# A change to a kernel

A Trainium2 kernel in raw Bass. Each change is traced through the code before it is run; then its result is given, and at the end why.

## The inputs

From the reference program:

~~~python
kernel_name = 'mk_rec_standalone_d1_rec_r8_b08e5a'
~~~

The reference program's inputs, by name, type and shape:

~~~text
r_dense_inputs: float32 [2048, 13]
r_sparse_inputs: int32 [2048, 26]
L0_rec_tables: float32 [26, 12500, 32]
L0_rec_w_z: float32 [26, 32, 256]
L0_rec_w_p: float32 [26, 26, 256]
L0_rec_l_b: float32 [256]
L0_rec_W1: float32 [269, 128]
L0_rec_b1: float32 [128]
L0_rec_Wf: float32 [128, 1]
L0_rec_bf: float32 [1]
~~~

## The kernel

This version passes the check below.

~~~python
from contextlib import ExitStack
import concourse.bass as bass
from concourse import mybir
F32 = mybir.dt.float32
I32 = mybir.dt.int32
U32 = mybir.dt.uint32
ALU = mybir.AluOpType
ACT = mybir.ActivationFunctionType
AX = mybir.AxisListType
P = 128
Q = 32
BANK = 512
DMA = 16
def pnn_kernel(nc, dense, sparse, tables, w_z, w_low, w_high, l_b, W1, b1, Wf, bf, out):
    BATCH, NF = sparse.shape
    ND = dense.shape[1]
    _, VOCAB, E = tables.shape
    NP, H = w_low.shape
    H1 = W1.shape[1]
    TILES = BATCH // P
    PER = P // E
    CH = (NF + PER - 1) // PER
    LAST = NF - PER * (CH - 1)
    HALVES = H // P
    QUADS = P // Q
    GROUPS = [(0, 4), (4, CH)]
    FIRST_TILES = 2
    BLOCKS = 3
    PB = NP // BLOCKS
    SUMS = [(0, 11), (11, 16), (16, 20), (20, 23), (23, NF)]
    assert E == Q and PER == QUADS and BATCH % P == 0 and ND <= Q and H1 == P
    assert NP == NF * (NF + 1) // 2 and PB * BLOCKS == NP and PB <= P and NF * E <= 2 * BANK
    table_rows = tables.rearrange("f v e -> (f v) e")
    def pairs_before(g):
        return g * (g + 1) // 2
    def chunk_rows(j):
        return E * (LAST if j == CH - 1 else PER)
    def group_fields(g):
        first, end = GROUPS[g]
        return PER * first, min(PER * end, NF)
    def group_of(f):
        return next(g for g in range(len(GROUPS)) if f < group_fields(g)[1])
    with ExitStack() as ctx:
        def sb(name, shape, dt=F32):
            return ctx.enter_context(nc.sbuf_tensor(name, shape, dt))
        def ps(name, shape):
            return ctx.enter_context(nc.psum_tensor(name, shape, F32))
        def sem(name):
            return ctx.enter_context(nc.semaphore(name))
        raw = sb("raw", [P, TILES, NF], I32)
        wrap = sb("wrap", [P, TILES, NF])
        bounded = sb("bounded", [P, TILES, NF])
        field_start = sb("field_start", [P, NF], I32)
        which = sb("which", [P, TILES, NF], U32)
        ident = sb("ident", [P, P])
        dense_in = sb("dense_in", [P, TILES, Q])
        dense_T = sb("dense_T", [ND, TILES, P])
        wz = sb("wz", [P, CH, H])
        w_pair = sb("w_pair", [PB, BLOCKS, H])
        w_back = sb("w_back", [PB, BLOCKS, H])
        w1 = sb("w1", [P, HALVES, H1])
        w1_dense = sb("w1_dense", [ND, H1])
        wf = sb("wf", [H1, 1])
        lb_col = sb("lb_col", [P, HALVES])
        b1_col = sb("b1_col", [H1, 1])
        bf_one = sb("bf_one", [1, 1])
        rows = sb("rows", [P, TILES, NF * E])
        field_rows = sb("field_rows", [P, CH, P])
        prod = sb("prod", [P, NP, E])
        pairs = sb("pairs", [P, 2, NP])
        pair_rows = sb("pair_rows", [PB, BLOCKS, P])
        hidden0 = sb("hidden0", [P, HALVES, P])
        hidden1 = sb("hidden1", [H1, P])
        scores = sb("scores", [1, BATCH])
        ps_turn = ps("ps_turn", [P, 2, BANK])
        ps_copy = ps("ps_copy", [P, 2, 2 * BANK])
        ps_pair = ps("ps_pair", [P, BANK])
        ps_h = ps("ps_h", [P, BANK])
        h0 = [ps_h[:, h * P:(h + 1) * P] for h in range(HALVES)]
        h1 = ps_h[:, HALVES * P:(HALVES + 1) * P]
        logit = ps_h[0:1, (HALVES + 1) * P:(HALVES + 2) * P]
        raw_in = sem("raw_in")
        rest_in = sem("rest_in")
        dense_loaded = sem("dense_loaded")
        wz_in = sem("wz_in")
        w_pair_in = sem("w_pair_in")
        mlp_in = sem("mlp_in")
        start_made = sem("start_made")
        ident_zero = sem("ident_zero")
        ident_made = sem("ident_made")
        wrap_made = sem("wrap_made")
        bounded_made = sem("bounded_made")
        which_made = sem("which_made")
        dense_zeroed = sem("dense_zeroed")
        w_pair_made = sem("w_pair_made")
        dense_turned = sem("dense_turned")
        dense_made = sem("dense_made")
        landed = [[sem(f"landed_{t}_{g}") for g in range(len(GROUPS))] for t in range(TILES)]
        copied = sem("copied")
        turned = sem("turned")
        laid = sem("laid")
        multiplied = sem("multiplied")
        summed = sem("summed")
        pairs_turned = sem("pairs_turned")
        pairs_laid = sem("pairs_laid")
        h0_summed = sem("h0_summed")
        hidden0_made = sem("hidden0_made")
        h1_summed = sem("h1_summed")
        hidden1_made = sem("hidden1_made")
        logit_made = sem("logit_made")
        scored = sem("scored")
        stored = sem("stored")
        NG = len(GROUPS)
        NS = len(SUMS)
        MLP_LOADS = 6
        block = ctx.enter_context(nc.Block())
        @block.sync
        def _(sp):
            indices = sparse.rearrange("(p t) f -> p t f", t=TILES)
            sp.dma_start(raw[:, 0:FIRST_TILES, :], indices[:, 0:FIRST_TILES, :]).then_inc(raw_in, DMA)
            sp.dma_start(raw[:, FIRST_TILES:, :], indices[:, FIRST_TILES:, :]).then_inc(rest_in, DMA)
            sp.wait_ge(dense_zeroed, 1)
            sp.dma_start(dense_in[:, :, 0:ND], dense.rearrange("(p t) d -> p t d", t=TILES)).then_inc(dense_loaded, DMA)
            wz_rows = w_z.rearrange("f e h -> (f e) h")
            sp.dma_start(wz[:, 0:CH - 1, :], wz_rows[0:(CH - 1) * P, :].rearrange("(j p) h -> p j h", p=P))\
                .then_inc(wz_in, DMA)
            sp.dma_start(wz[0:LAST * E, CH - 1, :], wz_rows[(CH - 1) * P:, :]).then_inc(wz_in, DMA)
            sp.dma_start(w_pair[:, :, :], w_low.rearrange("(c p) h -> p c h", p=PB)).then_inc(w_pair_in, DMA)
            sp.dma_start(w_back[:, :, :], w_high.rearrange("(c p) h -> p c h", p=PB)).then_inc(w_pair_in, DMA)
            sp.dma_start(w1[:, :, :], W1[0:H, :].rearrange("(c p) n -> p c n", p=P)).then_inc(mlp_in, DMA)
            sp.dma_start(w1_dense[:, :], W1[H:H + ND, :]).then_inc(mlp_in, DMA)
            sp.dma_start(wf[:, :], Wf[:, :]).then_inc(mlp_in, DMA)
            with nc.allow_non_contiguous_dma(reason="bias columns, a few hundred values"):
                sp.dma_start(lb_col[:, :], l_b.rearrange("(c p) -> p c", p=P)).then_inc(mlp_in, DMA)
                sp.dma_start(b1_col[:, :], b1.rearrange("(p o) -> p o", o=1)).then_inc(mlp_in, DMA)
            sp.dma_start(bf_one[:, :], bf.rearrange("(p o) -> p o", o=1)).then_inc(mlp_in, DMA)
            sp.wait_ge(scored, TILES)
            sp.dma_start(out.rearrange("b o -> o b"), scores[:, :]).then_inc(stored, DMA)
            sp.wait_ge(stored, DMA)
        @block.gpsimd
        def _(pool):
            nc.gpsimd.iota(field_start[:, :], pattern=[[VOCAB, NF]], base=0, channel_multiplier=0)\
                .then_inc(start_made, 1)
            nc.gpsimd.memset(ident[:, :], 0.0).then_inc(ident_zero, 1)
            pool.wait_ge(ident_zero, 1)
            nc.gpsimd.affine_select(out=ident[:, :], in_=ident[:, :], compare_op=ALU.not_equal, fill=1.0, base=0,
                                    pattern=[[-1, P]], channel_multiplier=1).then_inc(ident_made, 1)
            for t in range(TILES):
                if t == 0:
                    pool.wait_ge(which_made, 1)
                if t == FIRST_TILES:
                    pool.wait_ge(which_made, 2)
                for f in range(NF):
                    nc.gpsimd.indirect_dma_start(
                        rows[:, t, E * f:E * (f + 1)], None, table_rows,
                        bass.IndirectOffsetOnAxis(ap=which[:, t, f:f + 1], axis=0),
                    ).then_inc(landed[t][group_of(f)], DMA)
        @block.vector
        def _(dve):
            def indices(n, first, end):
                part = (slice(None), slice(first, end), slice(None))
                nc.vector.tensor_scalar(wrap[part], raw[part], 0.0, float(VOCAB), ALU.is_lt, ALU.mult)\
                    .then_inc(wrap_made, 1)
                dve.wait_ge(wrap_made, n)
                nc.vector.scalar_tensor_tensor(out=bounded[part], in0=raw[part], scalar=float(VOCAB - 1),
                                               in1=wrap[part], op0=ALU.min, op1=ALU.add).then_inc(bounded_made, 1)
                dve.wait_ge(bounded_made, n)
                starts = field_start[:, :].rearrange("p (o f) -> p o f", o=1).broadcast_to([P, end - first, NF])
                nc.vector.scalar_tensor_tensor(out=which[part], in0=bounded[part], scalar=0.0, in1=starts,
                                               op0=ALU.max, op1=ALU.add).then_inc(which_made, 1)
            def multiply(t, s):
                first, end = SUMS[s]
                for g in range(first, end):
                    own = rows[:, t, E * g:E * (g + 1)].rearrange("p (o e) -> p o e", o=1)
                    ins = nc.vector.tensor_tensor(
                        prod[:, pairs_before(g):pairs_before(g + 1), :],
                        ps_copy[:, t % 2, 0:E * (g + 1)].rearrange("p (f e) -> p f e", e=E),
                        own.broadcast_to([P, g + 1, E]), ALU.mult)
                ins.then_inc(multiplied, 1)
            def add_up(t, s):
                first, end = (pairs_before(g) for g in SUMS[s])
                nc.vector.tensor_reduce(pairs[:, t % 2, first:end], prod[:, first:end, :], AX.X, ALU.add)\
                    .then_inc(summed, 1)
            dve.wait_ge(raw_in, DMA)
            dve.wait_ge(start_made, 1)
            indices(1, 0, FIRST_TILES)
            nc.vector.memset(dense_in[:, :, :], 0.0).then_inc(dense_zeroed, 1)
            dve.wait_ge(rest_in, DMA)
            indices(2, FIRST_TILES, TILES)
            dve.wait_ge(dense_turned, 1)
            for u in range(QUADS):
                ins = nc.vector.tensor_scalar(dense_T[:, u:TILES:QUADS, :],
                                              ps_turn[Q * u:Q * u + ND, 0, :].rearrange("d (g b) -> d g b", b=P),
                                              0.0, None, ALU.max)
            ins.then_inc(dense_made, 1)
            dve.wait_ge(w_pair_in, 2 * DMA)
            nc.vector.tensor_tensor(w_pair[:, :, :], w_pair[:, :, :], w_back[:, :, :], ALU.add).then_inc(w_pair_made, 1)
            for t in range(TILES):
                if t >= 2:
                    dve.wait_ge(pairs_turned, t - 1)
                for s in range(NS + 1):
                    if s < NS:
                        dve.wait_ge(copied, NG * t + group_of(SUMS[s][1] - 1) + 1)
                        multiply(t, s)
                    if s:
                        dve.wait_ge(multiplied, NS * t + s)
                        add_up(t, s - 1)
        @block.scalar
        def _(act):
            def copy_fields(t):
                if t >= 2:
                    act.wait_ge(multiplied, NS * (t - 1))
                for g in range(NG):
                    first, end = group_fields(g)
                    act.wait_ge(landed[t][g], DMA * (end - first))
                    nc.scalar.copy(ps_copy[:, t % 2, E * first:E * end], rows[:, t, E * first:E * end])\
                        .then_inc(copied, 1)
            def lay(t):
                for g in range(NG):
                    first, end = GROUPS[g]
                    act.wait_ge(turned, NG * t + g + 1)
                    whole = end - 1 if end == CH else end
                    if end == CH:
                        n = chunk_rows(CH - 1)
                        nc.scalar.copy(field_rows[0:n, CH - 1, :],
                                       ps_turn[0:n, g, (CH - 1 - first) * P:(CH - first) * P])
                    nc.scalar.copy(field_rows[:, first:whole, :],
                                   ps_turn[:, g, 0:(whole - first) * P].rearrange("p (j b) -> p j b", b=P))\
                        .then_inc(laid, 1)
            copy_fields(0)
            for t in range(TILES):
                lay(t)
                if t + 1 < TILES:
                    copy_fields(t + 1)
                act.wait_ge(pairs_turned, t + 1)
                nc.scalar.copy(pair_rows[:, :, :], ps_pair[0:PB, 0:BLOCKS * P].rearrange("p (c b) -> p c b", b=P))\
                    .then_inc(pairs_laid, 1)
                if t == 0:
                    act.wait_ge(mlp_in, DMA * MLP_LOADS)
                act.wait_ge(h0_summed, t + 1)
                for h in range(HALVES):
                    ins = nc.scalar.activation(hidden0[:, h, :], h0[h], ACT.Relu, bias=lb_col[:, h:h + 1])
                ins.then_inc(hidden0_made, 1)
                act.wait_ge(h1_summed, t + 1)
                nc.scalar.activation(hidden1[:, :], h1, ACT.Relu, bias=b1_col[:, 0:1]).then_inc(hidden1_made, 1)
                act.wait_ge(logit_made, t + 1)
                nc.scalar.activation(scores[:, :].rearrange("o (b t) -> o t b", t=TILES)[:, t, :], logit, ACT.Sigmoid,
                                     bias=bf_one[:, 0:1]).then_inc(scored, 1)
        @block.tensor
        def _(pe):
            pe.wait_ge(ident_made, 1)
            pe.wait_ge(dense_loaded, DMA)
            for g in range(TILES // QUADS):
                ins = nc.tensor.transpose(ps_turn[:, 0, g * P:(g + 1) * P],
                                          dense_in[:, QUADS * g:QUADS * (g + 1), :].rearrange("p t d -> p (t d)"),
                                          ident[:, :])
            ins.then_inc(dense_turned, 1)
            pe.wait_ge(dense_made, 1)
            def turn(t):
                for g in range(NG):
                    first, end = GROUPS[g]
                    first_field, end_field = group_fields(g)
                    pe.wait_ge(landed[t][g], DMA * (end_field - first_field))
                    for j in range(first, end):
                        n = chunk_rows(j)
                        ins = nc.tensor.transpose(ps_turn[0:n, g, (j - first) * P:(j - first + 1) * P],
                                                  rows[:, t, j * P:j * P + n], ident[:, :])
                    ins.then_inc(turned, 1)
            turn(0)
            for t in range(TILES):
                if t == 0:
                    pe.wait_ge(wz_in, DMA * 2)
                else:
                    pe.wait_ge(scored, t)
                pe.wait_ge(laid, NG * (t + 1))
                for j in range(CH):
                    n = chunk_rows(j)
                    for h in range(HALVES):
                        nc.tensor.matmul(h0[h], wz[0:n, j, h * P:(h + 1) * P], field_rows[0:n, j, :],
                                         start=(j == 0 and h == 0), stop=False, skip_group_check=True)
                pe.wait_ge(summed, NS * (t + 1))
                if t:
                    pe.wait_ge(pairs_laid, t)
                for c in range(BLOCKS):
                    ins = nc.tensor.transpose(ps_pair[0:PB, c * P:(c + 1) * P],
                                              pairs[:, t % 2, c * PB:(c + 1) * PB], ident[:, :])
                ins.then_inc(pairs_turned, 1)
                if t == 0:
                    pe.wait_ge(w_pair_made, 1)
                    pe.wait_ge(mlp_in, DMA * MLP_LOADS)
                pe.wait_ge(pairs_laid, t + 1)
                for c in range(BLOCKS):
                    for h in range(HALVES):
                        ins = nc.tensor.matmul(h0[h], w_pair[:, c, h * P:(h + 1) * P], pair_rows[:, c, :],
                                               start=False, stop=(c == BLOCKS - 1), skip_group_check=True)
                ins.then_inc(h0_summed, 1)
                pe.wait_ge(hidden0_made, t + 1)
                nc.tensor.matmul(h1, w1_dense[:, :], dense_T[:, t, :], start=True, stop=False)
                for h in range(HALVES):
                    ins = nc.tensor.matmul(h1, w1[:, h, :], hidden0[:, h, :], start=False, stop=(h == HALVES - 1))
                ins.then_inc(h1_summed, 1)
                pe.wait_ge(hidden1_made, t + 1)
                nc.tensor.matmul(logit, wf[:, :], hidden1[:, :], start=True, stop=True).then_inc(logit_made, 1)
                if t + 1 < TILES:
                    turn(t + 1)
_INS = ['r_dense_inputs', 'r_sparse_inputs', 'L0_rec_tables', 'L0_rec_w_z', 'w_low', 'w_high', 'L0_rec_l_b',
        'L0_rec_W1', 'L0_rec_b1', 'L0_rec_Wf', 'L0_rec_bf']
def kernel(**inputs):
    import numpy as _np
    import concourse.bacc as _bacc
    from concourse import mybir as _mybir
    from concourse.bass_utils import run_bass_kernel_spmd as _run
    w_p = _np.asarray(inputs['L0_rec_w_p'])
    low = _np.array([(f, g) for g in range(w_p.shape[0]) for f in range(g + 1)])
    w_high = w_p[low[:, 1], low[:, 0]]
    w_high[low[:, 0] == low[:, 1]] = 0
    laid = dict(inputs, w_low=w_p[low[:, 0], low[:, 1]], w_high=w_high)
    nc = _bacc.Bacc("TRN2", target_bir_lowering=False, num_devices=1)
    arrays, args = {}, []
    for name in _INS:
        a = _np.ascontiguousarray(laid[name])
        arrays[f"in_{name}"] = a
        args.append(nc.dram_tensor(f"in_{name}", a.shape, _mybir.dt.from_np(a.dtype), kind="ExternalInput").ap())
    batch = inputs['r_dense_inputs'].shape[0]
    args.append(nc.dram_tensor("out_0", (batch, 1), _mybir.dt.float32, kind="ExternalOutput").ap())
    pnn_kernel(nc, *args)
    r = _run(nc, [arrays], core_ids=[0])
    return r.results[0]["out_0"]
~~~

## The check

Each version is built for the chip and then run in the instruction-level simulator with its race detector on. The run must end, and the outputs must be finite and agree with the reference within bounds. A version can fail by a data race, a semaphore race, a deadlock, NaN or inf, wrong values, a read of memory that it has not written, or a refusal by the build. The simulator fills memory that was never written with NaN and refuses most reads of bytes that still belong to an earlier tile.

## Change 1, to the kernel above

~~~diff
--- before.py
+++ after.py
@@ -11,6 +11,9 @@
 Q = 32
 BANK = 512
 DMA = 16
+UNITS = [(0, 4), (4, 8), (8, 12), (12, 16)] + [(f, f + 1) for f in range(16, 26)]
+STAGES = [(0, 4), (4, 8), (8, 10), (10, 12), (12, 13), (13, 14)] + [(f, f + 1) for f in range(14, 26)]
+PAIRS = 384
 def pnn_kernel(nc, dense, sparse, tables, w_z, w_low, w_high, l_b, W1, b1, Wf, bf, out):
     BATCH, NF = sparse.shape
     ND = dense.shape[1]
@@ -23,23 +26,33 @@
     LAST = NF - PER * (CH - 1)
     HALVES = H // P
     QUADS = P // Q
-    GROUPS = [(0, 4), (4, CH)]
-    FIRST_TILES = 2
-    BLOCKS = 3
-    PB = NP // BLOCKS
-    SUMS = [(0, 11), (11, 16), (16, 20), (20, 23), (23, NF)]
-    assert E == Q and PER == QUADS and BATCH % P == 0 and ND <= Q and H1 == P
-    assert NP == NF * (NF + 1) // 2 and PB * BLOCKS == NP and PB <= P and NF * E <= 2 * BANK
-    table_rows = tables.rearrange("f v e -> (f v) e")
+    K = BANK // P
+    ROUNDS = TILES // K
+    FIRST_TILES = K
+    BLOCKS = NP // P
+    NU = len(UNITS)
+    NS = len(STAGES)
+    MOVES = [tuple(range(j, min(j + 2, CH))) for j in range(0, CH, 2)]
+    NM = len(MOVES)
+    PRODS = 3
     def pairs_before(g):
         return g * (g + 1) // 2
+    def stage_pairs(s):
+        first, end = STAGES[s]
+        return pairs_before(end) - pairs_before(first)
+    def chunk_fields(j):
+        return LAST if j == CH - 1 else PER
     def chunk_rows(j):
-        return E * (LAST if j == CH - 1 else PER)
-    def group_fields(g):
-        first, end = GROUPS[g]
-        return PER * first, min(PER * end, NF)
-    def group_of(f):
-        return next(g for g in range(len(GROUPS)) if f < group_fields(g)[1])
+        return E * chunk_fields(j)
+    def unit_of(f):
+        return next(u for u, (first, end) in enumerate(UNITS) if first <= f < end)
+    def stage_of(f):
+        return next(s for s, (first, end) in enumerate(STAGES) if first <= f < end)
+    NPAIRS = pairs_before(NF)
+    MOST = max(stage_pairs(s) for s in range(NS))
+    assert E == Q and PER == QUADS and BATCH % (P * K) == 0 and ND <= Q and H1 == P
+    assert NPAIRS <= NP == PAIRS and NP % P == 0 and UNITS[-1][1] == STAGES[-1][1] == NF
+    table_rows = tables.rearrange("f v e -> (f v) e")
     with ExitStack() as ctx:
         def sb(name, shape, dt=F32):
             return ctx.enter_context(nc.sbuf_tensor(name, shape, dt))
@@ -56,29 +69,28 @@
         dense_in = sb("dense_in", [P, TILES, Q])
         dense_T = sb("dense_T", [ND, TILES, P])
         wz = sb("wz", [P, CH, H])
-        w_pair = sb("w_pair", [PB, BLOCKS, H])
-        w_back = sb("w_back", [PB, BLOCKS, H])
+        w_pair = sb("w_pair", [P, BLOCKS, H])
+        w_back = sb("w_back", [P, BLOCKS, H])
         w1 = sb("w1", [P, HALVES, H1])
         w1_dense = sb("w1_dense", [ND, H1])
         wf = sb("wf", [H1, 1])
         lb_col = sb("lb_col", [P, HALVES])
         b1_col = sb("b1_col", [H1, 1])
         bf_one = sb("bf_one", [1, 1])
-        rows = sb("rows", [P, TILES, NF * E])
-        field_rows = sb("field_rows", [P, CH, P])
-        prod = sb("prod", [P, NP, E])
-        pairs = sb("pairs", [P, 2, NP])
-        pair_rows = sb("pair_rows", [PB, BLOCKS, P])
-        hidden0 = sb("hidden0", [P, HALVES, P])
-        hidden1 = sb("hidden1", [H1, P])
+        rows = sb("rows", [P, 2, NF, K, E])
+        rows_T = sb("rows_T", [P, 2, 2, PER, K, Q])
+        field_rows = sb("field_rows", [P, CH, K, P])
+        prod = sb("prod", [P, PRODS, K * MOST * E])
+        pairs = sb("pairs", [P, K, NP])
+        pairs_T = sb("pairs_T", [P, 2, K, QUADS, Q])
+        pair_rows = sb("pair_rows", [P, BLOCKS, K, P])
+        hidden0 = sb("hidden0", [P, HALVES, BANK])
+        hidden1 = sb("hidden1", [H1, BANK])
         scores = sb("scores", [1, BATCH])
-        ps_turn = ps("ps_turn", [P, 2, BANK])
-        ps_copy = ps("ps_copy", [P, 2, 2 * BANK])
-        ps_pair = ps("ps_pair", [P, BANK])
-        ps_h = ps("ps_h", [P, BANK])
-        h0 = [ps_h[:, h * P:(h + 1) * P] for h in range(HALVES)]
-        h1 = ps_h[:, HALVES * P:(HALVES + 1) * P]
-        logit = ps_h[0:1, (HALVES + 1) * P:(HALVES + 2) * P]
+        ps_copy = ps("ps_copy", [P, 2, PER, K, E])
+        ps_h0 = ps("ps_h0", [P, 2, HALVES, BANK])
+        ps_h1 = ps("ps_h1", [P, BANK])
+        ps_end = ps("ps_end", [P, BANK])
         raw_in = sem("raw_in")
         rest_in = sem("rest_in")
         dense_loaded = sem("dense_loaded")
@@ -92,27 +104,28 @@
         bounded_made = sem("bounded_made")
         which_made = sem("which_made")
         dense_zeroed = sem("dense_zeroed")
+        pairs_zeroed = sem("pairs_zeroed")
         w_pair_made = sem("w_pair_made")
         dense_turned = sem("dense_turned")
         dense_made = sem("dense_made")
-        landed = [[sem(f"landed_{t}_{g}") for g in range(len(GROUPS))] for t in range(TILES)]
+        landed = [[sem(f"landed_{r}_{u}") for u in range(NU)] for r in range(ROUNDS)]
         copied = sem("copied")
-        turned = sem("turned")
-        laid = sem("laid")
         multiplied = sem("multiplied")
         summed = sem("summed")
+        rows_turned = sem("rows_turned")
+        rows_laid = sem("rows_laid")
         pairs_turned = sem("pairs_turned")
         pairs_laid = sem("pairs_laid")
-        h0_summed = sem("h0_summed")
+        lz_summed = sem("lz_summed")
+        lp_summed = sem("lp_summed")
         hidden0_made = sem("hidden0_made")
         h1_summed = sem("h1_summed")
         hidden1_made = sem("hidden1_made")
         logit_made = sem("logit_made")
         scored = sem("scored")
         stored = sem("stored")
-        NG = len(GROUPS)
-        NS = len(SUMS)
         MLP_LOADS = 6
+        BLOCK_END = [next(g for g in range(NF) if pairs_before(g + 1) >= min(P * (c + 1), NPAIRS)) for c in range(BLOCKS)]
         block = ctx.enter_context(nc.Block())
         @block.sync
         def _(sp):
@@ -125,8 +138,8 @@
             sp.dma_start(wz[:, 0:CH - 1, :], wz_rows[0:(CH - 1) * P, :].rearrange("(j p) h -> p j h", p=P))\
                 .then_inc(wz_in, DMA)
             sp.dma_start(wz[0:LAST * E, CH - 1, :], wz_rows[(CH - 1) * P:, :]).then_inc(wz_in, DMA)
-            sp.dma_start(w_pair[:, :, :], w_low.rearrange("(c p) h -> p c h", p=PB)).then_inc(w_pair_in, DMA)
-            sp.dma_start(w_back[:, :, :], w_high.rearrange("(c p) h -> p c h", p=PB)).then_inc(w_pair_in, DMA)
+            sp.dma_start(w_pair[:, :, :], w_low.rearrange("(c p) h -> p c h", p=P)).then_inc(w_pair_in, DMA)
+            sp.dma_start(w_back[:, :, :], w_high.rearrange("(c p) h -> p c h", p=P)).then_inc(w_pair_in, DMA)
             sp.dma_start(w1[:, :, :], W1[0:H, :].rearrange("(c p) n -> p c n", p=P)).then_inc(mlp_in, DMA)
             sp.dma_start(w1_dense[:, :], W1[H:H + ND, :]).then_inc(mlp_in, DMA)
             sp.dma_start(wf[:, :], Wf[:, :]).then_inc(mlp_in, DMA)
@@ -134,7 +147,7 @@
                 sp.dma_start(lb_col[:, :], l_b.rearrange("(c p) -> p c", p=P)).then_inc(mlp_in, DMA)
                 sp.dma_start(b1_col[:, :], b1.rearrange("(p o) -> p o", o=1)).then_inc(mlp_in, DMA)
             sp.dma_start(bf_one[:, :], bf.rearrange("(p o) -> p o", o=1)).then_inc(mlp_in, DMA)
-            sp.wait_ge(scored, TILES)
+            sp.wait_ge(scored, ROUNDS)
             sp.dma_start(out.rearrange("b o -> o b"), scores[:, :]).then_inc(stored, DMA)
             sp.wait_ge(stored, DMA)
         @block.gpsimd
@@ -145,16 +158,21 @@
             pool.wait_ge(ident_zero, 1)
             nc.gpsimd.affine_select(out=ident[:, :], in_=ident[:, :], compare_op=ALU.not_equal, fill=1.0, base=0,
                                     pattern=[[-1, P]], channel_multiplier=1).then_inc(ident_made, 1)
-            for t in range(TILES):
-                if t == 0:
+            for r in range(ROUNDS):
+                if r == 0:
                     pool.wait_ge(which_made, 1)
-                if t == FIRST_TILES:
+                if r == 1:
                     pool.wait_ge(which_made, 2)
+                if r >= 2:
+                    pool.wait_ge(multiplied, NS * (r - 1))
+                    pool.wait_ge(rows_turned, CH * (r - 1))
                 for f in range(NF):
-                    nc.gpsimd.indirect_dma_start(
-                        rows[:, t, E * f:E * (f + 1)], None, table_rows,
-                        bass.IndirectOffsetOnAxis(ap=which[:, t, f:f + 1], axis=0),
-                    ).then_inc(landed[t][group_of(f)], DMA)
+                    for k in range(K):
+                        t = K * r + k
+                        nc.gpsimd.indirect_dma_start(
+                            rows[:, r % 2, f, k, :], None, table_rows,
+                            bass.IndirectOffsetOnAxis(ap=which[:, t, f:f + 1], axis=0),
+                        ).then_inc(landed[r][unit_of(f)], DMA)
         @block.vector
         def _(dve):
             def indices(n, first, end):
@@ -168,141 +186,210 @@
                 starts = field_start[:, :].rearrange("p (o f) -> p o f", o=1).broadcast_to([P, end - first, NF])
                 nc.vector.scalar_tensor_tensor(out=which[part], in0=bounded[part], scalar=0.0, in1=starts,
                                                op0=ALU.max, op1=ALU.add).then_inc(which_made, 1)
-            def multiply(t, s):
-                first, end = SUMS[s]
+            def products(n, s):
+                first, end = STAGES[s]
+                return prod[:, n % PRODS, 0:K * stage_pairs(s) * E].rearrange("p (k n e) -> p k n e", k=K, e=E)
+            def multiply(r, s):
+                n = NS * r + s
+                first, end = STAGES[s]
+                dve.wait_ge(copied, NU * r + unit_of(end - 1) + 1)
+                if n >= PRODS:
+                    dve.wait_ge(summed, n - PRODS + 1)
                 for g in range(first, end):
-                    own = rows[:, t, E * g:E * (g + 1)].rearrange("p (o e) -> p o e", o=1)
-                    ins = nc.vector.tensor_tensor(
-                        prod[:, pairs_before(g):pairs_before(g + 1), :],
-                        ps_copy[:, t % 2, 0:E * (g + 1)].rearrange("p (f e) -> p f e", e=E),
-                        own.broadcast_to([P, g + 1, E]), ALU.mult)
+                    own = ps_copy[:, (g // PER) % 2, g % PER, :, :].rearrange("p k (o e) -> p k o e", o=1)
+                    at = pairs_before(g) - pairs_before(first)
+                    ins = nc.vector.tensor_tensor(products(n, s)[:, :, at:at + g + 1, :],
+                                                  own.broadcast_to([P, K, g + 1, E]),
+                                                  rows[:, r % 2, 0:g + 1, :, :].rearrange("p f k e -> p k f e"), ALU.mult)
                 ins.then_inc(multiplied, 1)
-            def add_up(t, s):
-                first, end = (pairs_before(g) for g in SUMS[s])
-                nc.vector.tensor_reduce(pairs[:, t % 2, first:end], prod[:, first:end, :], AX.X, ALU.add)\
-                    .then_inc(summed, 1)
+            def add_up(r, s):
+                n = NS * r + s
+                first, end = (pairs_before(g) for g in STAGES[s])
+                dve.wait_ge(multiplied, n + 1)
+                if r and s == 0:
+                    dve.wait_ge(pairs_turned, BLOCKS * r)
+                nc.vector.tensor_reduce(pairs[:, :, first:end], products(n, s), AX.X, ALU.add).then_inc(summed, 1)
+            def turn_rows(r, j):
+                n = chunk_fields(j)
+                m = next(m for m, js in enumerate(MOVES) if j in js)
+                for u in range(unit_of(PER * j), unit_of(PER * j + n - 1) + 1):
+                    first, end = UNITS[u]
+                    dve.wait_ge(landed[r][u], DMA * K * (end - first))
+                if NM * r + m >= 2:
+                    dve.wait_ge(rows_laid, NM * r + m - 1)
+                nc.vector.transpose(rows_T[:, (NM * r + m) % 2, j % 2, 0:n, :, :].rearrange("p f k b -> p (f k b)"),
+                                    rows[:, r % 2, PER * j:PER * j + n, :, :].rearrange("p f k e -> p (f k e)"))\
+                    .then_inc(rows_turned, 1)
+            def turn_pairs(r, c):
+                n = BLOCKS * r + c
+                dve.wait_ge(summed, NS * r + stage_of(BLOCK_END[c]) + 1)
+                if n >= 2:
+                    dve.wait_ge(pairs_laid, n - 1)
+                nc.vector.transpose(pairs_T[:, n % 2, :, :, :].rearrange("p k c b -> p k (c b)"),
+                                    pairs[:, :, P * c:P * (c + 1)]).then_inc(pairs_turned, 1)
             dve.wait_ge(raw_in, DMA)
             dve.wait_ge(start_made, 1)
             indices(1, 0, FIRST_TILES)
             nc.vector.memset(dense_in[:, :, :], 0.0).then_inc(dense_zeroed, 1)
             dve.wait_ge(rest_in, DMA)
             indices(2, FIRST_TILES, TILES)
+            nc.vector.memset(pairs[:, :, NPAIRS:NP], 0.0).then_inc(pairs_zeroed, 1)
+            dve.wait_ge(pairs_zeroed, 1)
             dve.wait_ge(dense_turned, 1)
             for u in range(QUADS):
                 ins = nc.vector.tensor_scalar(dense_T[:, u:TILES:QUADS, :],
-                                              ps_turn[Q * u:Q * u + ND, 0, :].rearrange("d (g b) -> d g b", b=P),
+                                              ps_end[Q * u:Q * u + ND, :].rearrange("d (g b) -> d g b", b=P),
                                               0.0, None, ALU.max)
             ins.then_inc(dense_made, 1)
             dve.wait_ge(w_pair_in, 2 * DMA)
             nc.vector.tensor_tensor(w_pair[:, :, :], w_pair[:, :, :], w_back[:, :, :], ALU.add).then_inc(w_pair_made, 1)
-            for t in range(TILES):
-                if t >= 2:
-                    dve.wait_ge(pairs_turned, t - 1)
+            for r in range(ROUNDS):
                 for s in range(NS + 1):
                     if s < NS:
-                        dve.wait_ge(copied, NG * t + group_of(SUMS[s][1] - 1) + 1)
-                        multiply(t, s)
+                        first, end = STAGES[s]
+                        if end % PER == 0 or end == NF:
+                            turn_rows(r, (end - 1) // PER)
+                        multiply(r, s)
                     if s:
-                        dve.wait_ge(multiplied, NS * t + s)
-                        add_up(t, s - 1)
+                        add_up(r, s - 1)
+                        for c in range(BLOCKS):
+                            if stage_of(BLOCK_END[c]) == s - 1:
+                                turn_pairs(r, c)
         @block.scalar
         def _(act):
-            def copy_fields(t):
-                if t >= 2:
-                    act.wait_ge(multiplied, NS * (t - 1))
-                for g in range(NG):
-                    first, end = group_fields(g)
-                    act.wait_ge(landed[t][g], DMA * (end - first))
-                    nc.scalar.copy(ps_copy[:, t % 2, E * first:E * end], rows[:, t, E * first:E * end])\
-                        .then_inc(copied, 1)
-            def lay(t):
-                for g in range(NG):
-                    first, end = GROUPS[g]
-                    act.wait_ge(turned, NG * t + g + 1)
-                    whole = end - 1 if end == CH else end
-                    if end == CH:
-                        n = chunk_rows(CH - 1)
-                        nc.scalar.copy(field_rows[0:n, CH - 1, :],
-                                       ps_turn[0:n, g, (CH - 1 - first) * P:(CH - first) * P])
-                    nc.scalar.copy(field_rows[:, first:whole, :],
-                                   ps_turn[:, g, 0:(whole - first) * P].rearrange("p (j b) -> p j b", b=P))\
-                        .then_inc(laid, 1)
-            copy_fields(0)
-            for t in range(TILES):
-                lay(t)
-                if t + 1 < TILES:
-                    copy_fields(t + 1)
-                act.wait_ge(pairs_turned, t + 1)
-                nc.scalar.copy(pair_rows[:, :, :], ps_pair[0:PB, 0:BLOCKS * P].rearrange("p (c b) -> p c b", b=P))\
-                    .then_inc(pairs_laid, 1)
-                if t == 0:
+            def copy_fields(r, u):
+                first, end = UNITS[u]
+                j = first // PER
+                if j >= 2:
+                    act.wait_ge(multiplied, NS * r + stage_of(PER * (j - 1) - 1) + 1)
+                elif r:
+                    before = CH - 2 + (CH + j) % 2
+                    act.wait_ge(multiplied, NS * (r - 1) + stage_of(min(PER * (before + 1), NF) - 1) + 1)
+                act.wait_ge(landed[r][u], DMA * K * (end - first))
+                nc.scalar.copy(ps_copy[:, j % 2, first % PER:first % PER + end - first, :, :],
+                               rows[:, r % 2, first:end, :, :]).then_inc(copied, 1)
+            def lay_rows(r, m):
+                js = MOVES[m]
+                act.wait_ge(rows_turned, CH * r + js[-1] + 1)
+                if r:
+                    act.wait_ge(lz_summed, CH * (r - 1) + js[-1] + 1)
+                for u in range(PER):
+                    n = sum(u < chunk_fields(j) for j in js)
+                    for q in range(QUADS):
+                        if n:
+                            ins = nc.scalar.copy(field_rows[Q * u:Q * (u + 1), js[0]:js[0] + n, :, Q * q:Q * (q + 1)],
+                                                 rows_T[Q * q:Q * (q + 1), (NM * r + m) % 2, 0:n, u, :, :])
+                ins.then_inc(rows_laid, 1)
+            def lay_pairs(r, c):
+                n = BLOCKS * r + c
+                act.wait_ge(pairs_turned, n + 1)
+                if r:
+                    act.wait_ge(lp_summed, BLOCKS * (r - 1) + c + 1)
+                for u in range(QUADS):
+                    for q in range(QUADS):
+                        ins = nc.scalar.copy(pair_rows[Q * u:Q * (u + 1), c, :, Q * q:Q * (q + 1)],
+                                             pairs_T[Q * q:Q * (q + 1), n % 2, :, u, :])
+                ins.then_inc(pairs_laid, 1)
+            def make_hidden0(r):
+                if r == 0:
                     act.wait_ge(mlp_in, DMA * MLP_LOADS)
-                act.wait_ge(h0_summed, t + 1)
+                else:
+                    act.wait_ge(h1_summed, r)
+                act.wait_ge(lp_summed, BLOCKS * (r + 1))
                 for h in range(HALVES):
-                    ins = nc.scalar.activation(hidden0[:, h, :], h0[h], ACT.Relu, bias=lb_col[:, h:h + 1])
-                ins.then_inc(hidden0_made, 1)
-                act.wait_ge(h1_summed, t + 1)
-                nc.scalar.activation(hidden1[:, :], h1, ACT.Relu, bias=b1_col[:, 0:1]).then_inc(hidden1_made, 1)
-                act.wait_ge(logit_made, t + 1)
-                nc.scalar.activation(scores[:, :].rearrange("o (b t) -> o t b", t=TILES)[:, t, :], logit, ACT.Sigmoid,
+                    nc.scalar.activation(hidden0[:, h, :], ps_h0[:, r % 2, h, :], ACT.Relu, bias=lb_col[:, h:h + 1])\
+                        .then_inc(hidden0_made, 1)
+            def make_hidden1(r):
+                act.wait_ge(h1_summed, r + 1)
+                if r:
+                    act.wait_ge(logit_made, r)
+                nc.scalar.activation(hidden1[:, :], ps_h1[:, :], ACT.Relu, bias=b1_col[:, 0:1])\
+                    .then_inc(hidden1_made, 1)
+            def make_scores(r):
+                act.wait_ge(logit_made, r + 1)
+                places = scores[:, :].rearrange("o (b t) -> o t b", t=TILES)[:, K * r:K * (r + 1), :]
+                nc.scalar.activation(places, ps_end[0:1, :].rearrange("o (t b) -> o t b", b=P), ACT.Sigmoid,
                                      bias=bf_one[:, 0:1]).then_inc(scored, 1)
+            for r in range(ROUNDS):
+                for u, (first, end) in enumerate(UNITS):
+                    copy_fields(r, u)
+                    if r and first == 4:
+                        make_hidden0(r - 1)
+                    if r and first == 8:
+                        make_hidden1(r - 1)
+                    if r and first == 12:
+                        make_scores(r - 1)
+                    for m, js in enumerate(MOVES):
+                        if end == min(PER * (js[-1] + 1), NF):
+                            lay_rows(r, m)
+                    if first == 18:
+                        lay_pairs(r, 0)
+                    if first == 24:
+                        lay_pairs(r, 1)
+                lay_pairs(r, 2)
+            make_hidden0(ROUNDS - 1)
+            make_hidden1(ROUNDS - 1)
+            make_scores(ROUNDS - 1)
         @block.tensor
         def _(pe):
             pe.wait_ge(ident_made, 1)
             pe.wait_ge(dense_loaded, DMA)
             for g in range(TILES // QUADS):
-                ins = nc.tensor.transpose(ps_turn[:, 0, g * P:(g + 1) * P],
+                ins = nc.tensor.transpose(ps_end[:, g * P:(g + 1) * P],
                                           dense_in[:, QUADS * g:QUADS * (g + 1), :].rearrange("p t d -> p (t d)"),
                                           ident[:, :])
             ins.then_inc(dense_turned, 1)
             pe.wait_ge(dense_made, 1)
-            def turn(t):
-                for g in range(NG):
-                    first, end = GROUPS[g]
-                    first_field, end_field = group_fields(g)
-                    pe.wait_ge(landed[t][g], DMA * (end_field - first_field))
-                    for j in range(first, end):
-                        n = chunk_rows(j)
-                        ins = nc.tensor.transpose(ps_turn[0:n, g, (j - first) * P:(j - first + 1) * P],
-                                                  rows[:, t, j * P:j * P + n], ident[:, :])
-                    ins.then_inc(turned, 1)
-            turn(0)
-            for t in range(TILES):
-                if t == 0:
+            def sum_lz(r, j):
+                if r == 0 and j == 0:
                     pe.wait_ge(wz_in, DMA * 2)
+                if r >= 2 and j == 0:
+                    pe.wait_ge(hidden0_made, HALVES * (r - 1))
+                m = next(m for m, js in enumerate(MOVES) if j in js)
+                pe.wait_ge(rows_laid, NM * r + m + 1)
+                n = chunk_rows(j)
+                for h in range(HALVES):
+                    ins = nc.tensor.matmul(ps_h0[:, r % 2, h, :], wz[0:n, j, h * P:(h + 1) * P],
+                                           field_rows[0:n, j, :, :].rearrange("p t b -> p (t b)"),
+                                           start=(j == 0), stop=False)
+                ins.then_inc(lz_summed, 1)
+            def sum_lp(r, c):
+                if r == 0 and c == 0:
+                    pe.wait_ge(w_pair_made, 1)
+                pe.wait_ge(pairs_laid, BLOCKS * r + c + 1)
+                for h in range(HALVES):
+                    ins = nc.tensor.matmul(ps_h0[:, r % 2, h, :], w_pair[:, c, h * P:(h + 1) * P],
+                                           pair_rows[:, c, :, :].rearrange("p t b -> p (t b)"),
+                                           start=False, stop=(c == BLOCKS - 1))
+                ins.then_inc(lp_summed, 1)
+            def sum_h1(r):
+                if r == 0:
+                    pe.wait_ge(mlp_in, DMA * MLP_LOADS)
                 else:
-                    pe.wait_ge(scored, t)
-                pe.wait_ge(laid, NG * (t + 1))
-                for j in range(CH):
-                    n = chunk_rows(j)
-                    for h in range(HALVES):
-                        nc.tensor.matmul(h0[h], wz[0:n, j, h * P:(h + 1) * P], field_rows[0:n, j, :],
-                                         start=(j == 0 and h == 0), stop=False, skip_group_check=True)
-                pe.wait_ge(summed, NS * (t + 1))
-                if t:
-                    pe.wait_ge(pairs_laid, t)
-                for c in range(BLOCKS):
-                    ins = nc.tensor.transpose(ps_pair[0:PB, c * P:(c + 1) * P],
-                                              pairs[:, t % 2, c * PB:(c + 1) * PB], ident[:, :])
-                ins.then_inc(pairs_turned, 1)
-                if t == 0:
-                    pe.wait_ge(w_pair_made, 1)
-                    pe.wait_ge(mlp_in, DMA * MLP_LOADS)
-                pe.wait_ge(pairs_laid, t + 1)
-                for c in range(BLOCKS):
-                    for h in range(HALVES):
-                        ins = nc.tensor.matmul(h0[h], w_pair[:, c, h * P:(h + 1) * P], pair_rows[:, c, :],
-                                               start=False, stop=(c == BLOCKS - 1), skip_group_check=True)
-                ins.then_inc(h0_summed, 1)
-                pe.wait_ge(hidden0_made, t + 1)
-                nc.tensor.matmul(h1, w1_dense[:, :], dense_T[:, t, :], start=True, stop=False)
+                    pe.wait_ge(hidden1_made, r)
+                nc.tensor.matmul(ps_h1[:, :], w1_dense[:, :],
+                                 dense_T[:, K * r:K * (r + 1), :].rearrange("d t b -> d (t b)"), start=True, stop=False)
                 for h in range(HALVES):
-                    ins = nc.tensor.matmul(h1, w1[:, h, :], hidden0[:, h, :], start=False, stop=(h == HALVES - 1))
+                    pe.wait_ge(hidden0_made, HALVES * r + h + 1)
+                    ins = nc.tensor.matmul(ps_h1[:, :], w1[:, h, :], hidden0[:, h, :], start=False, stop=(h == HALVES - 1))
                 ins.then_inc(h1_summed, 1)
-                pe.wait_ge(hidden1_made, t + 1)
-                nc.tensor.matmul(logit, wf[:, :], hidden1[:, :], start=True, stop=True).then_inc(logit_made, 1)
-                if t + 1 < TILES:
-                    turn(t + 1)
+            def sum_logit(r):
+                pe.wait_ge(hidden1_made, r + 1)
+                if r:
+                    pe.wait_ge(scored, r)
+                nc.tensor.matmul(ps_end[0:1, :], wf[:, :], hidden1[:, :], start=True, stop=True).then_inc(logit_made, 1)
+            for r in range(ROUNDS):
+                if r:
+                    sum_h1(r - 1)
+                for m, js in enumerate(MOVES):
+                    for j in js:
+                        sum_lz(r, j)
+                    if r and m == 0:
+                        sum_logit(r - 1)
+                    if m:
+                        sum_lp(r, m - 1)
+            sum_h1(ROUNDS - 1)
+            sum_logit(ROUNDS - 1)
 _INS = ['r_dense_inputs', 'r_sparse_inputs', 'L0_rec_tables', 'L0_rec_w_z', 'w_low', 'w_high', 'L0_rec_l_b',
         'L0_rec_W1', 'L0_rec_b1', 'L0_rec_Wf', 'L0_rec_bf']
 def kernel(**inputs):
@@ -311,10 +398,14 @@
     from concourse import mybir as _mybir
     from concourse.bass_utils import run_bass_kernel_spmd as _run
     w_p = _np.asarray(inputs['L0_rec_w_p'])
-    low = _np.array([(f, g) for g in range(w_p.shape[0]) for f in range(g + 1)])
-    w_high = w_p[low[:, 1], low[:, 0]]
-    w_high[low[:, 0] == low[:, 1]] = 0
-    laid = dict(inputs, w_low=w_p[low[:, 0], low[:, 1]], w_high=w_high)
+    places = [(f, g) for g in range(w_p.shape[0]) for f in range(g + 1)]
+    w_low = _np.zeros((PAIRS, w_p.shape[2]), w_p.dtype)
+    w_high = _np.zeros_like(w_low)
+    for i, (f, g) in enumerate(places):
+        w_low[i] = w_p[f, g]
+        if f < g:
+            w_high[i] = w_p[g, f]
+    laid = dict(inputs, w_low=w_low, w_high=w_high)
     nc = _bacc.Bacc("TRN2", target_bir_lowering=False, num_devices=1)
     arrays, args = {}, []
     for name in _INS:
~~~

### Trace

1. Hunks in order.
   - New tables UNITS (14), STAGES (18) and PAIRS=384.
   - Derived sizes. The old reading of `ps_turn[..., 0, :]` as four groups of 128 fixes TILES=16, so K=4, ROUNDS=4, CH=7, LAST=2, BLOCKS=3 and MOVES=(0,1),(2,3),(4,5),(6).
   - Buffers: `rows` becomes two slots; `rows_T`, `pairs_T`, three `prod` slots and a new `pairs` appear. PSUM becomes `ps_copy`, `ps_h0`, `ps_h1`, `ps_end`.
   - Semaphores: 4x14 `landed`, plus `rows_turned`, `rows_laid`, `lz_summed`, `lp_summed`.
   - Pool gathers per (r, f, k). DVE multiplies, reduces and transposes. ACT copies and lays. PE runs 512-column matmuls. The host pads the pair weights.

2. Space. PSUM: `ps_copy` 2x4x4x32 = 1024 floats = 2 banks, `ps_h0` 4, `ps_h1` 1, `ps_end` 1, total 8 of 8. In SBUF, `rows` falls from 53,248 to 26,624 B and `prod` from 44,928 to 3x4x26x32x4 = 39,936 B (MOST=26). The new `rows_T` is 8 KiB and `field_rows` grows to 14 KiB. No pressure. Fewer than 100 semaphores of the 256 on the core, of which some are reserved.

3. Are the DVE operands legal? `own` is [k, 0-step f, e], three free dims; `rows` as k f e is also three. One input is in PSUM and one in SBUF, which respects the Trainium skill's rule (PSUM page) of at most one PSUM tensor input. The reduce reads [k, n, 32] into [k, n]. Legal on these counts.

4. Transpose layout. The Trainium skill's VectorE page says the DVE transposes 32x32 blocks independently. So `rows_T[32q+e, f, k, b] = rows[32q+b, f, k, e]`. The ACT copy puts it at `field_rows[32u+e, j, k, 32q+b]`, with field 4j+u, which is the row order of `wz`. For move 3, n is 1 for u=0,1 and 0 for u=2,3, so rows 0..63 are written, and `chunk_rows(6)` is 64. `pairs_T` works alike with 128c+32u+p. Columns 351..383 are zeroed by `nc.vector.memset(pairs[:, :, NPAIRS:NP], 0.0)` and waited on; host weights there are zero too. Whether the builder takes the 3-D pairs pattern is not shown.

5. `rows` reuse. r=2 waits `multiplied` 18 and `rows_turned` 7, so round 0 is fully read by DVE. Round 0's ACT copies precede those multiplies through `copied`. For r=3 the counts are 36 and 14. Closed.

6. `prod` slots: n=3 waits `summed` 1, n=71 waits 69; each is the reduction of n-3. `rows_T`: move M waits `rows_laid` M-1, so M=2 waits 1, M=15 waits 14. `pairs_T`: n=2 waits `pairs_laid` 1. `pairs` stage 0 of round 1 waits `pairs_turned` 3. All protect the slot's former user.

7. Deadlock? In round 0 ACT copies units 0 and 1, then `lay_rows(0,0)` waits 2 turns, issued by DVE at stages 0 and 1, which need only those copies. Move 1 waits 4 turns; j=3 is turned at stage 7 before its multiply, and field 14 needs only unit 3. `lay_pairs(0)` comes after copying field 18; DVE turns block 0 after multiplying field 16. Block 1 (BLOCK_END 22) turns after field 23, already copied. Move 3 needs the turn before field 25. In round 1 ACT runs `make_hidden0(0)` before `lay_rows(1,0)`; it needs `lp_summed` 3, which PE finishes before its round 1. PE then runs `sum_h1(0)`, `sum_lz(1,0..1)`, `sum_logit(0)`, and ACT's order matches. No cycle.

8. Accumulation. Each half of `ps_h0` has its own bank, started only at j=0. Round 2 reuses slot 0 after `hidden0_made` 2, round 3 after 4. `ps_end` is shared by the dense transposes and the logit: PE waits `dense_made`, later `scored`. `ps_h1` waits `hidden1_made`. Sound.

9. `ps_copy` by address. Chunk j lies in bank j%2. For j=2 ACT waits stage 0; for j=4, fields up to 11 (stage 3); for r=1, j=0, before=6 and `multiplied` 18; for j=1, before=5, stage 15, count 16. No field's own bytes are overwritten early.

10. `ps_copy` by bank. `ps_copy[:, (g // PER) % 2, g % PER, :, :]`: one chunk's four fields, 4x128 floats, fill exactly one 2 KiB bank. Fields 0..15 come as whole-chunk units, so ACT writes a chunk's bank once before any DVE read of it. From field 16 units are single: fields 16, 17, 18, 19 are four ACT writes into bank 0. Is field 17's write ordered against DVE's read of field 16?
   - DVE waits `copied >= NU*r + unit_of(16) + 1`, that is 5 in round 0, then multiplies reading bank 0 on all 128 partitions.
   - ACT for field 17 has j=4: it waits `multiplied >= stage_of(11)+1 = 4` and `landed[0][5]`. Neither waits on DVE's field-16 multiply (count 9).
   - DVE's wait at 5 does not cover `copied` 6 either.
   So an ACT write and a DVE read of the same bank and all quadrants are unordered.

11. Does disjoint addressing excuse it? The Trainium skill's PSUM page says that ScalarE against VectorE on one bank and quadrant collides even at disjoint columns, and that the hardware does not arbitrate. So it does not. The old code avoided this: its group 0 was 16 x 32 = 512 floats, one full bank, and group 1 lay in the next.

12. Can they overlap in time? Field 16's multiply covers 4x17x32 = 2176 elements, over 2 us at one element per cycle. Four more gathers for field 17 may land within it or just before. The same holds for 18, 19, for 20..23 in bank 1 and for 24, 25 in bank 0. Where rows landed early, ACT may finish a chunk while DVE is in the other bank, so actual overlap depends on schedule; the missing order does not.

13. Weighing: addressing, counts, waits and layout close. The one open place is bank sharing in `ps_copy` among single-field units. It first arises in round 0 at field 17 against the multiply of field 16. The forecast is a PSUM bank race; the main doubt is whether the detector flags ACT against DVE when their times do not meet.

Verdict before the run: it fails with a data race (chance of passing: 39 in 100).

### Result

The version failed with a data race.

~~~text
PsumBankConflict: PSUM bank conflict (core 0): DVE READ(ps_copy) and the earlier Activation WRITE(ps_copy) both use PSUM bank 0, partitions 0-31, and nothing orders them: the earlier instruction is Activation instruction #39 and engine DVE is only synchronized with Activation instructions through #37.
Prior Instruction I-1944 : ACT TensorCopy wait:S[landed_0_6]>=64 out=[dt.float32@ps_copy_set+256:[[1024, 128], [1, 128]]] in=[dt.float32@rows_set+2304:[[6656, 128], [1, 128]]]  update:S[copied]++1
Current Instruction I-1409 : DVE TensorTensor wait:S[summed]>=6 out=[dt.float32@prod_set+6656:[[9984, 128], [1, 2176]]] in=[dt.float32@ps_copy_set:[[1024, 128], [32, 4], [0, 17], [1, 32]], dt.float32@rows_set:[[6656, 128], [32, 4], [128, 17], [1, 32]]] op=AluOpType.mult  update:S[multiplied]++1
~~~

## Trying a fix

Step 10 found it. The ACT write at `ps_copy_set+256`, waiting on `landed_0_6`, is field 18; the DVE read with 17 fields is field 16's multiply, synchronized only through #37. DVE must wait for the whole chunk; then `lay_pairs(r, 0)` must follow field 19's copy.

~~~diff
--- before.py
+++ after.py
@@ -193,5 +193,5 @@
                 n = NS * r + s
                 first, end = STAGES[s]
-                dve.wait_ge(copied, NU * r + unit_of(end - 1) + 1)
+                dve.wait_ge(copied, NU * r + unit_of(min(PER * ((end - 1) // PER + 1), NF) - 1) + 1)
                 if n >= PRODS:
                     dve.wait_ge(summed, n - PRODS + 1)
@@ -323,5 +323,5 @@
                         if end == min(PER * (js[-1] + 1), NF):
                             lay_rows(r, m)
-                    if first == 18:
+                    if first == 19:
                         lay_pairs(r, 0)
                     if first == 24:
~~~

Field 16 now waits for `copied` 8, fields 20 and 24 for 12 and 14, so every bank write precedes its reads; the existing `multiplied` waits order the next chunk. The risk is a cycle: block 0 turns after field 16's multiply, which needs field 19, now copied before `lay_pairs(r, 0)`. Block 1 needs only field 23, copied before its wait. A hidden fault in a later round or in the transposes remains possible, but passing is likelier. Chance of passing: 83 in 100.

The patched version passed the check.

The check ran to its end, so the waits order the `ps_copy` accesses and moving `lay_pairs(r, 0)` leaves no cycle; nothing was run on a chip. This is a cure. It gives up overlap within a chunk: field 16's multiply can no longer start before field 19 is copied. The two hunks ran only together. Making UNITS follow the chunks, with the `lay_pairs` conditions refitted, is another place to mend.

## Why change 1 failed

The rule that decides the case is that two engines' accesses to one PSUM bank and quadrant need an order, whatever the addresses. It comes from the message, and the Trainium skill's PSUM page agrees. Before the change, one ACT copy filled each group's bank, DVE waited for that copy through `copied`, and a slot's next copy waited for `multiplied`. A chip would be harmed when the accesses meet in time: that page reports an error status and wrong data.

The trace in hindsight. The forecast was right, and steps 10 and 11 decided it; both hold. Step 13 puts the first case at field 17; the message names field 18's write against the same read, and field 17's write is unordered by the same waits. The result settles the doubt in step 13: the checker objects to the missing order, and the message claims no overlap in time. Steps 2 and 8 take HALVES as 2, which `H // P` gives for the printed shapes. Step 3 leaves operand limits beyond its counts open, and step 4 leaves the builder's view of the 3-D transpose pattern open, though the patched version passes with the same pattern. Step 7's order for `lay_pairs(0)`, after field 18, no longer serves once DVE waits for field 19, which is why the patched version moves it.

To carry over. When a change splits one PSUM copy into several smaller ones, check by bank and quadrant, not by address, that every two accesses by different engines are ordered, here each later ScalarE write against every VectorE read of the pieces already in that bank.
